# A change to a kernel

A Trainium2 kernel in raw Bass. Each change is traced through the code before it is run; then its result is given, and at the end why.

## The inputs

From the reference program:

~~~python
kernel_name = 'mk_xattn_seq_d1_seqx_r2_f32fa6'
~~~

The reference program's inputs, by name, type and shape:

~~~text
x: float32 [2, 2048, 640]
ctx_768: float32 [2, 128, 384]
L0_xattn_Wq: float32 [640, 640]
L0_xattn_Wk: float32 [384, 640]
L0_xattn_Wv: float32 [384, 640]
L0_xattn_Wq_ca: float32 [4, 640]
L0_xattn_Wk_ca: float32 [384, 640]
L0_xattn_Wv_ca: float32 [384, 640]
L0_xattn_Wout: float32 [640, 640]
L0_xattn_b_out: float32 [640]
~~~

## The kernel

This version passes the check below. Parts that the changes do not touch are left out, as marked.

~~~python
import numpy as np
import concourse.bass as bass
from concourse import mybir
from contextlib import ExitStack
F32, F32R = mybir.dt.float32, mybir.dt.float32r
ALU, ACT, AX = mybir.AluOpType, mybir.ActivationFunctionType, mybir.AxisListType
P = 128
B, S, H = 2, 2048, 640
NH, D = 8, 80
CAD = 384
NT = 4
NK = P - NT
SCALE = float(D) ** -0.5
TILES = S // P
KT = H // P
CT = CAD // P
SETS, R = 2, 4
SW = R * NK
BANK = 512
SLOTS = 32
HALF = H // 2
CHUNKS = TILES // 2
ORDER = (3, 0, 1, 2)
ES = R + 1
UNITS = CT * NH // 2
HALVES = (range(UNITS // 2), range(UNITS // 2, UNITS))
VW_ORDER = [12, 13, 14, 15] + list(range(12))
MXB = CHUNKS * UNITS
def gather_pairs():
    index = np.linspace(0, CAD - 1, S).astype(np.int64)
    assert (index == (np.arange(S) * (CAD - 1)) // (S - 1)).all()
    return [(i, c) for i in range(TILES)
            for c in range(index[i * P] // P, index[i * P + P - 1] // P + 1)]
def build(nc, x, ctx_in, wq, wk, wv, wqca, wkca, wvca, wout, bout, out):
    pairs = gather_pairs()
    ctx = ExitStack()
    with ctx:
        def sb(name, shape, dt=F32):
            return ctx.enter_context(nc.sbuf_tensor(name, shape, dt))
        def sem(name):
            return ctx.enter_context(nc.semaphore(name))
# ... lines 42 to 48 left out
        mm_hi = sb("mm_hi", [P, KT * SETS * BANK], F32R)
        mm_lo = sb("mm_lo", [P, KT * SETS * BANK], F32R)
# ... lines 51 to 72 left out
        with nc.sbuf_tensor("ex", [P, TILES, NH, NK], F32) as ex:
            pass
        with (nc.sbuf_tensor("wq_in", [P, KT, H], F32) as wq_in, nc.sbuf_tensor("wkv_in", [P, 4, CT, H], F32) as wkv_in,
              nc.sbuf_tensor("ctx_tok", [P, B, CAD], F32) as ctx_tok, nc.sbuf_tensor("ctxT", [P, CT, B, P], F32) as ctxT,
              nc.sbuf_tensor("ones_row", [1, P], F32) as ones_row, nc.sbuf_tensor("wqca_in", [NT, H], F32) as wqca_in):
            pass
        reserve_ex = sb("reserve_ex", [P, TILES * NH * NK])
        with nc.sbuf_tensor("hs1", [P, CT, NH, D], F32) as hs1:
            pass
        with nc.sbuf_tensor("e", [P, ES, CAD], F32) as e:
            pass
        with nc.sbuf_tensor("kv_next", [D, NH, 2, P], F32) as kv_next:
            pass
        xT_hi = sb("xT_hi", [P, 2, KT, P], F32R)
        xT_lo = sb("xT_lo", [P, 2, KT, P], F32R)
        with nc.sbuf_tensor("gT", [P, SETS, S], F32R) as gT:
            with nc.sbuf_tensor("aTm", [P, R, CAD], F32R) as aTm:
                pass
            with nc.sbuf_tensor("ns0", [D + 1, R, CAD], F32) as ns0:
                pass
        with nc.sbuf_tensor("ns1", [D + 1, R, CAD], F32) as ns1:
            pass
        with nc.sbuf_tensor("hs1T", [P, CT, KT, P], F32) as hs1T:
            pass
        probs = sb("probs", [P, 2, NH, P])
        pT_hi = sb("pT_hi", [P, 2, NH, P], F32R)
        pT_lo = sb("pT_lo", [P, 2, NH, P], F32R)
        res = sb("res", [P, 2, H])
        PS = ctx.enter_context(nc.psum_tensor("PS", [P, 8, BANK], F32))
        def flat(first, banks=2):
            return PS[:, first:first + banks, :].rearrange("p b n -> p (b n)")
        def scores_of(u):
            return PS[:, 4 + 2 * u:6 + 2 * u, :]
        def g_of(u):
            return scores_of(u)[:, :, SW:SW + R * NT].rearrange("p s (r t) -> p s r t", r=R)
        assert ES * CAD + 4 * R * (D + 1) <= 12 * HALF
        def e_half(half):
            return half[:, 0:ES * CAD].rearrange("p (r n) -> p r n", r=ES)
        def xb_half(half):
            return half[:, ES * CAD:ES * CAD + 4 * R * (D + 1)].rearrange("p (k n) -> p k n", k=4)
        def mm(half):
            return half[:, :].rearrange("p (k s n) -> p k s n", k=KT, s=SETS)
        def vw(half):
            return half[:, :].rearrange("p (h f n) -> p h f n", h=NH, f=2)
        def nsum_of(h):
            return (ns0, ns1)[h // R][:, h % R, :]
        def vw_bank(n):
            return {14: 2, 15: 3}.get(n, 6 + n % 2)
        wqT_kept = nc.dram_tensor("wqT_kept", (D, NH, H), F32, kind="Internal").ap()
        kv_kept = nc.dram_tensor("kv_kept", (D, NH, 2, P), F32, kind="Internal").ap()
        sel_made, mask_made, gs_set = sem("sel_made"), sem("mask_made"), sem("gs_set")
        ident0, ident_made = sem("ident0"), sem("ident_made")
        wca_ps, wca_made = sem("wca_ps"), sem("wca_made")
        ctx_in_s, wkv_in_s, wq_in_s, wout_in_s = sem("ctx_loaded"), [sem("wk_loaded"), sem("wv_loaded")], sem("wq_loaded"), sem("wout_loaded")
# ... lines 127 to 136 left out
        vw_ps, vwh_made, vwl_made = sem("vw_ps"), sem("vwh_made"), sem("vwl_made")
# ... lines 138 to 140 left out
        xh_made, xl_made, ehi_made, elo_made, elo3_made = (sem("xh_made"), sem("xl_made"), sem("ehi_made"), sem("elo_made"),
                                                           sem("elo3_made"))
# ... lines 143 to 146 left out
        gk_made, sT_ps, e_made, pv_done, eh3_made = sem("gk_made"), sem("sT_ps"), sem("e_made"), sem("pv_done"), sem("eh3_made")
# ... lines 148 to 152 left out
        stored = [sem("stored0"), sem("stored1")]
# ... lines 154 to 157 left out
        def _(sp):
            sp.dma_start(wqca_in[:, :], wqca).then_inc(stored[0], 16)
            sp.dma_start(wq_in[:, :, :], wq.rearrange("(j p) n -> p j n", p=P)).then_inc(wq_in_s, 16)
            sp.dma_start(ctx_tok[:, :, :], ctx_in.rearrange("b t n -> t b n")).then_inc(ctx_in_s, 16)
            for w, ready in ((wk, 0), (wkca, 1), (wv, 2), (wvca, 3)):
                sp.dma_start(wkv_in[:, ready], w.rearrange("(c p) n -> p c n", p=P)).then_inc(wkv_in_s[ready // 2], 16)
            sp.wait_ge(mask_made, 3)
            sp.dma_start(kv[D:D + 1, 0, 1, :], ones_row[:, :]).then_inc(stored[1], 16)
            sp.wait_ge(wqT_made, NH)
            sp.dma_start(wqT_kept, wh[0:D, :, :]).then_inc(kept, 16)
# ... lines 168 to 171 left out
                def load_x(i, u):
                    sp.dma_start(xin[:, u, :], x_rows[bass.ds(i * P + b * S, P), :]).then_inc(x_in[u], 16)
# ... lines 174 to 187 left out
                    def load_xb(kt, k):
                        sp.dma_start(xb[:, k, :, 0:D], x_rows[bass.ds(kt * P + b * S, P), s * R * D:(s + 1) * R * D]
                                     .rearrange("p (r d) -> p r d", r=R)).then_inc(xb_in[k], 16)
# ... lines 191 to 206 left out
                def store(i, u):
                    sp.wait_ge(res_made, i + (b * TILES + 2))
                    sp.dma_start(out_rows[bass.ds(i * P + b * S, P), :], res[:, u, :]).then_inc(stored[u], 16)
# ... lines 210 to 216 left out
            for u in range(2):
                sp.wait_ge(stored[u], 16 + B * TILES // 2 * 16)
            sp.wait_ge(kept, 32)
        @block.gpsimd
        def _(pool):
            nc.gpsimd.memset(one[:, :], 1.0).then_inc(ident0, 1)
            nc.gpsimd.memset(ident[:, :], 0.0).then_inc(ident0, 1)
            nc.gpsimd.memset(headmask[:, :, :], 1.0).then_inc(ident0, 1)
            pool.wait_ge(ident0, 3)
            nc.gpsimd.affine_select(out=ident[:, :], in_=ident[:, :], compare_op=ALU.not_equal, fill=1.0, base=0,
                                    pattern=[[-1, P]], channel_multiplier=1).then_inc(ident_made, 1)
            nc.gpsimd.affine_select(out=headmask[:, :, :], in_=headmask[:, :, :], compare_op=ALU.is_ge, fill=0.0, base=0,
                                    pattern=[[P, KT], [-D, NH]], channel_multiplier=1).then_inc(ident0, 1)
            pool.wait_ge(ident0, 4)
            nc.gpsimd.affine_select(out=headmask[:, :, :], in_=headmask[:, :, :], compare_op=ALU.is_gt, fill=0.0, base=D,
                                    pattern=[[-P, KT], [D, NH]], channel_multiplier=-1).then_inc(mask_made, 1)
            nc.gpsimd.memset(ones_row[:, :], 1.0).then_inc(mask_made, 1)
            pool.wait_ge(mask_made, 2)
            nc.gpsimd.memset(ones_row[:, NK:P], 0.0).then_inc(mask_made, 1)
            nc.gpsimd.memset(sel[:, :, :], 1.0).then_inc(sel_made, 1)
            pool.wait_ge(sel_made, 1)
            for n, (i, c) in enumerate(pairs):
                base = (CAD - 1) * P * i - (S - 1) * P * c
                nc.gpsimd.affine_select(out=sel[:, n, :], in_=sel[:, n, :], compare_op=ALU.is_ge, fill=0.0, base=base,
                                        pattern=[[CAD - 1, P]], channel_multiplier=-(S - 1)).then_inc(sel_made, 1)
            pool.wait_ge(sel_made, 1 + len(pairs))
            for n, (i, c) in enumerate(pairs):
                base = (CAD - 1) * P * i - (S - 1) * P * c
# ... lines 245 to 247 left out
            with pool.Fori(0, B) as b:
                def key_stack(s, kt, k):
                    nc.gpsimd.tensor_tensor(gk[:, k, :], gT[:, s, bass.ds(kt * P, P)].bitcast(F32),
                                            one[:, 0:1].broadcast_to([P, P]), ALU.mult).then_inc(gk_made, 1)
                def x_low(kt, k):
                    pool.wait_ge(xh_made, b * 2 * TILES + kt + 1)
                    nc.gpsimd.tensor_tensor(xb_half(mm_lo)[:, k, :], xb[:, k].rearrange("p r d -> p (r d)"),
                                            xb_half(mm_hi)[:, k, :].bitcast(F32), ALU.subtract).then_inc(xl_made, 1)
                def low3(kt, k):
                    at3 = R - 1 + k % 2
                    pool.wait_ge(eh3_made, b * 2 * TILES + kt + 1)
                    nc.gpsimd.tensor_tensor(e_half(mm_lo)[:, at3, :], e[:, at3, :], e_half(mm_hi)[:, at3, :].bitcast(F32),
                                            ALU.subtract).then_inc(elo3_made, 1)
                pool.wait_ge(gT_made, (b + 1) * TILES)
                key_stack(0, 0, 0)
                key_stack(0, 1, 1)
                x_low(0, 0)
                for s in range(SETS):
                    at = s * TILES
                    def step(kt, k, first=False, last=False):
                        if not (first and s == 0 and k < 2):
                            pool.wait_ge(sT_ps, b * 128 + at * 4 + kt * 4 + (4 * k - 4))
                        if last and k >= 2:
                            if s + 1 < SETS:
                                key_stack(s + 1, k - 2, k - 2)
                        else:
                            key_stack(s, kt + (k + 2), (k + 2) % 4)
                        if not (last and k == 3 and s + 1 == SETS):
                            x_low(kt + (at + k + 1), (k + 1) % 4)
                        low3(kt + (at + k), k)
                    for k in range(4):
                        step(0, k, first=True)
                    with pool.Fori(1, TILES // 4 - 1) as nkt:
# ... lines 281 to 283 left out
                    for k in range(4):
                        step(TILES - 4, k, last=True)
                pool.wait_ge(rinv_made, (b + 1) * TILES)
                pool.wait_ge(s2_ps, b + 1)
                def normalise(i, u, first=False):
                    nc.gpsimd.tensor_tensor(probs[:, u, :, 0:NK], ex[:, bass.ds(i, 1)].rearrange("p a h k -> p (a h) k"),
                                            rinv[:, bass.ds(i, 1), :].rearrange("p a h -> p (a h)").unsqueeze(2)
                                            .broadcast_to([P, NH, NK]), ALU.mult)
                    if first:
                        pool.wait_ge(p2x_made, b + 1)
                    nc.gpsimd.tensor_tensor(probs[:, u, :, NK:P], p2x[:, bass.ds(i, 1)].rearrange("p a h k -> p (a h) k"),
                                            one[:, 0:1].unsqueeze(2).broadcast_to([P, NH, NT]), ALU.mult).then_inc(probs_made, 1)
                normalise(0, 0, True)
                normalise(1, 1)
                with pool.Fori(1, TILES // 2) as ni:
                    i = ni * 2
                    for u in range(2):
                        pool.wait_ge(pT_ps, b * TILES + i + (u - 1))
                        normalise(i + u, u)
        @block.scalar
        def _(act):
            for h in range(NH):
                act.wait_ge(wqT_ps, h + 1)
                nc.scalar.activation(wh[0:D, h, :], flat(2 * (h % 2))[0:D, 0:H], ACT.Copy).then_inc(wqT_made, 1)
            with act.Fori(0, B) as b:
                for n in range(KT * SETS):
                    act.wait_ge(mm_ps, b * KT * SETS + n + 1)
                    nc.scalar.activation(mm(mm_hi)[:, n // 2, n % 2, 0:SW].rearrange("p (r k) -> p r k", r=R),
                                         PS[:, n % 4, :].rearrange("p (r k) -> p r k", r=R)[:, :, 0:NK],
                                         ACT.Copy).then_inc(mmh_made, 1)
                act.wait_ge(aTm_ps, b + 1)
                act.wait_ge(aTm_zero, b + 1)
                for r in range(R):
                    nc.scalar.activation(aTm[r * SLOTS:r * SLOTS + 16, r, :], PS[r * SLOTS:r * SLOTS + 16, 2, 0:CAD],
                                         ACT.Copy).then_inc(aTm_made, 1)
                def xT(i, u, ring=True):
                    act.wait_ge(xT_ps, b * TILES + i + 1)
                    if ring:
                        act.wait_ge(sc_ps, b * TILES + i + (-1))
                    nc.scalar.activation(xT_hi[:, u].rearrange("p k n -> p (k n)"), flat(0)[:, 0:H],
                                         ACT.Copy).then_inc(xTh_made, 1)
                def soft(i, u):
                    act.wait_ge(negmax_made, b * TILES + i + 1)
                    for h in range(NH):
                        last = nc.scalar.activation(
                            ex[:, bass.ds(i, 1), h, :].rearrange("p a k -> p (a k)"),
                            scores_of(u)[:, h // R, (h % R) * NK:(h % R + 1) * NK], ACT.Exp,
                            bias=negmax[:, u, h:h + 1], scale=SCALE, accum_out=sums[:, u, h:h + 1])
                    last.then_inc(exp_made, 1)
                def g(i):
                    act.wait_ge(gT_ps, b * TILES + i + 1)
                    nc.scalar.activation(gT[:, :, bass.ds(i * P, P)], PS[:, 1, P:P + SETS * P].rearrange("p (s n) -> p s n", s=SETS),
                                         ACT.Copy).then_inc(gT_made, 1)
# ... lines 337 to 352 left out
                g(TILES - 1)
                soft(TILES - 1, 1)
                def vw_high(*ns):
                    for n in ns:
                        act.wait_ge(vw_ps, b * 2 * NH + VW_ORDER.index(n) + 1)
                        nc.scalar.activation(vw(mm_hi)[:, n // 2, n % 2, :], PS[:, vw_bank(n), 0:HALF], ACT.Copy).then_inc(vwh_made, 1)
                vw_high(12, 13)
                for s in range(SETS):
                    act.wait_ge(aT_ps, b * SETS + 1 + s)
                    nc.scalar.activation(aT[:, s, :], PS[:, s, 0:CAD], ACT.Copy).then_inc(aT_made, 1)
                def x_high(kt, k):
                    act.wait_ge(xb_in[k], b * 128 + (kt - k) * 4 + 16)
                    nc.scalar.activation(xb_half(mm_hi)[:, k, :], xb[:, k].rearrange("p r d -> p (r d)"), ACT.Copy)\
                        .then_inc(xh_made, 1)
                def take_sums(s, r):
                    act.wait_ge(pv_done, b * 128 + s * 64 + (61 + r))
                    nc.scalar.activation(nsum_of(s * R + r), PS[0:D + 1, r, 0:CAD], ACT.Copy).then_inc(nsa_made, 1)
                def key_exps(kt, k, next_x=True, sums_too=False):
                    for n, r in enumerate(ORDER):
                        act.wait_ge(sT_ps, b * 128 + kt * 4 + (n + 1))
                        at = R - 1 + k % 2 if r == R - 1 else r
                        nc.scalar.activation(e[:, at, :], PS[:, 4 + r, 0:CAD], ACT.Exp, scale=SCALE).then_inc(e_made, 1)
                        if r == R - 1:
                            nc.scalar.activation(e_half(mm_hi)[:, at, :], PS[:, 4 + r, 0:CAD], ACT.Exp, scale=SCALE).then_inc(eh3_made, 1)
                        if sums_too and r in (0, 2):
                            take_sums(0, r)
                        if r == 1 and next_x:
                            x_high(kt + 1, (k + 1) % 4)
                vw_high(14, 15)
                x_high(0, 0)
                for s in range(SETS):
                    at = s * TILES
                    for k in range(4):
                        key_exps(at + k, k, sums_too=(s == 1 and k == 0))
                    with act.Fori(1, TILES // 4 - 1) as nkt:
                        kt = nkt * 4
                        for k in range(4):
                            key_exps(kt + (at + k), k)
                    for k in range(4):
                        key_exps(at + TILES - 4 + k, k, next_x=(k < 3 or s + 1 < SETS))
                for r in (0, 2):
                    take_sums(1, r)
                def hT(c):
                    act.wait_ge(hT_ps, b * CT + c + 1)
                    nc.scalar.activation(hs1T[:, c].rearrange("p k n -> p (k n)"), flat((4, 2, 4)[c])[:, 0:H],
                                         ACT.Copy).then_inc(hT_made, 1)
# ... lines 399 to 401 left out
                hT(1)
                vw_high(6, 7)
                hT(2)
                vw_high(8, 9)
                act.wait_ge(s2_made, b + 1)
                nc.scalar.activation(e2[:, :, :], s2[:, :, :], ACT.Exp, scale=SCALE).then_inc(e2_made, 1)
                vw_high(10, 11)
                def pT(i, u, ring=True):
                    act.wait_ge(pT_ps, b * TILES + i + 1)
                    if ring:
                        act.wait_ge(out_ps, b * TILES + i + (-1))
                    nc.scalar.activation(pT_hi[:, u].rearrange("p h n -> p (h n)"), flat(2 * u), ACT.Copy).then_inc(pTh_made, 1)
                pT(0, 0, False)
# ... lines 415 to 420 left out
        def _(dve):
# ... lines 422 to 435 left out
            dve.wait_ge(ctxT_ps, 1)
            nc.vector.tensor_copy(ctxT[:, :, :, :].rearrange("p c b n -> p (c b n)"), flat(4)[:, 0:B * CAD]).then_inc(ctxT_made, 1)
            dve.wait_ge(ctxT_made, 1)
            nc.vector.tensor_copy(caT[:, :, :, :], ctxT[:, :, :, NK:P].rearrange("p c b t -> p b c t")).then_inc(caT_made, 1)
# ... lines 440 to 444 left out
            with dve.Fori(0, B) as b:
# ... lines 446 to 448 left out
                def as_half(c, lo):
                    return as_[:, c, :, 0:16].rearrange("p h (a l t) -> p h a l t", a=2, l=2)[:, :, :, lo, :]
                def ca(c):
                    return caT[:, bass.ds(b, 1), c, :].rearrange("p a t -> p (a t)").unsqueeze(1).unsqueeze(1)\
                        .broadcast_to([P, NH, 2, NT])
# ... lines 454 to 473 left out
                def xT(i, u):
                    dve.wait_ge(xTh_made, b * TILES + i + 1)
                    nc.vector.tensor_tensor(xT_lo[:, u].rearrange("p k n -> p (k n)"), flat(0)[:, 0:H],
                                            xT_hi[:, u].bitcast(F32).rearrange("p k n -> p (k n)"), ALU.subtract).then_inc(xTl_made, 1)
                def gs_half(u, s, lo):
                    return gs[:, u, s * R:(s + 1) * R, 8 * lo:8 * lo + 8].rearrange("p r (a t) -> p r a t", a=2)
                def g_rep(u, s):
                    return g_of(u)[:, s].unsqueeze(2).broadcast_to([P, R, 2, NT])
                def soft(i, u, first=False):
# ... lines 483 to 496 left out
                    dve.wait_ge(gs_made, b * TILES + i + 1)
                    nc.vector.tensor_scalar(negmax[:, u, :], top[:, u, :], -SCALE, None, ALU.mult).then_inc(negmax_made, 1)
                def inv(i, u):
                    dve.wait_ge(exp_made, b * TILES + i + 1)
                    nc.vector.reciprocal(rinv[:, bass.ds(i, 1), :].rearrange("p a h -> p (a h)"), sums[:, u, :]).then_inc(rinv_made, 1)
                def units(chunk, ps, banks=2):
                    for p in ps:
                        dve.wait_ge(mx_ps, b * MXB + chunk * UNITS + p + 1)
                        nc.vector.tensor_reduce(mpart[:, bass.ds(chunk, 1), 2 * p:2 * p + 2].rearrange("p a n -> p (a n)"),
                                                PS[:, 2 + p % banks, :].rearrange("p (h n) -> p h n", h=2), AX.X, ALU.max)\
                            .then_inc(mx_made, 1)
# ... lines 508 to 532 left out
                dve.wait_ge(mpart_made, b + 1)
                nc.vector.tensor_scalar(as_[:, :, :, 16].bitcast(F32R), mraw[:, :, :], -1.0, None, ALU.mult).then_inc(asm_hi, 1)
                dve.wait_ge(asm_hi, b + 1)
                nc.vector.scalar_tensor_tensor(as_[:, :, :, 17].bitcast(F32R), mraw[:, :, :], -1.0, as_[:, :, :, 16],
                                               ALU.mult, ALU.subtract).then_inc(asm_made, 1)
                def vw_low(*ns):
                    for n in ns:
                        dve.wait_ge(vwh_made, b * 2 * NH + VW_ORDER.index(n) + 1)
                        nc.vector.tensor_tensor(vw(mm_lo)[:, n // 2, n % 2, :], PS[:, vw_bank(n), 0:HALF],
                                                vw(mm_hi)[:, n // 2, n % 2, :].bitcast(F32), ALU.subtract).then_inc(vwl_made, 1)
                vw_low(12, 13, 14, 15)
                def take_sums(s, r):
                    dve.wait_ge(pv_done, b * 128 + s * 64 + (61 + r))
                    nc.vector.tensor_copy(nsum_of(s * R + r), PS[0:D + 1, r, 0:CAD]).then_inc(nsd_made, 1)
                for s in range(SETS):
                    def high(kt, r):
                        dve.wait_ge(e_made, b * 128 + s * 64 + kt * 4 + (r + 2))
                        nc.vector.tensor_copy(e_half(mm_hi)[:, r, :], e[:, r, :]).then_inc(ehi_made, 1)
                    def low(kt, r):
                        dve.wait_ge(ehi_made, b * 96 + s * 48 + kt * 3 + (r + 1))
                        nc.vector.tensor_tensor(e_half(mm_lo)[:, r, :], e[:, r, :], e_half(mm_hi)[:, r, :].bitcast(F32),
                                                ALU.subtract).then_inc(elo_made, 1)
                    def exp_halves(kt, sums_too=False):
                        high(kt, 0)
                        low(kt, 0)
                        if sums_too:
                            take_sums(0, 1)
                        high(kt, 1)
                        high(kt, 2)
                        low(kt, 1)
                        low(kt, 2)
                        if sums_too:
                            take_sums(0, 3)
                    exp_halves(0, s == 1)
                    with dve.Fori(1, TILES) as kt:
                        exp_halves(kt)
                for r in (1, 3):
                    take_sums(1, r)
                def value_rows(c):
                    at = (0, 2, 0)[c]
                    ps = PS[:, at:at + 2, 0:R * (D + 1)].rearrange("p s (r d) -> p s r d", r=R)
                    dve.wait_ge(nT_ps, b * CT + c + 1)
                    nc.vector.reciprocal(rl[:, c, :].rearrange("p (s r) -> p s r", s=SETS), ps[:, :, :, D]).then_inc(rl_made, 1)
                    dve.wait_ge(rl_made, b * CT + c + 1)
                    for s in range(SETS):
                        last = nc.vector.tensor_tensor(hs1[:, c, s * R:(s + 1) * R, :], ps[:, s, :, 0:D],
                                                       rl[:, c, s * R:(s + 1) * R].unsqueeze(2).broadcast_to([P, R, D]), ALU.mult)
                    last.then_inc(hs1_made, 1)
# ... lines 581 to 589 left out
                dve.wait_ge(m2_made, b + 1)
                nc.vector.tensor_tensor(s2[:, :, :], sc2, m2[:, :].unsqueeze(2).broadcast_to([P, CT * NH, NT]), ALU.subtract).then_inc(s2_made, 1)
                dve.wait_ge(e2_made, b + 1)
                nc.vector.tensor_reduce(l2[:, :], e2[:, :, :], AX.X, ALU.add).then_inc(l2_made, 1)
                dve.wait_ge(l2_made, b + 1)
                nc.vector.reciprocal(r2[:, :], l2[:, :]).then_inc(r2_made, 1)
                dve.wait_ge(r2_made, b + 1)
                nc.vector.tensor_tensor(p2[:, :, :].rearrange("p c (h t) -> p (c h) t", t=NT), e2[:, :, :],
                                        r2[:, :].unsqueeze(2).broadcast_to([P, CT * NH, NT]), ALU.mult).then_inc(p2_made, 1)
                vw_low(10, 11)
                dve.wait_ge(p2x_ps, b + 1)
                nc.vector.tensor_copy(p2x[:, :, :, :].rearrange("p i h t -> p (i h t)"), PS[:, 1, :]).then_inc(p2x_made, 1)
                def pT(i, u):
                    dve.wait_ge(pTh_made, b * TILES + i + 1)
                    nc.vector.tensor_tensor(pT_lo[:, u].rearrange("p h n -> p (h n)"), flat(2 * u),
                                            pT_hi[:, u].bitcast(F32).rearrange("p h n -> p (h n)"), ALU.subtract).then_inc(pTl_made, 1)
                def add_x(i, u):
                    dve.wait_ge(out_ps, b * TILES + i + 1)
                    dve.wait_ge(x_in[u], b * TILES * 16 + (TILES // 2 + 1) * 16 + (i - u) * 8)
                    dve.wait_ge(stored[u], 16 + b * (TILES // 2) * 16 + (i - u) * 8)
                    nc.vector.tensor_tensor(res[:, u, :].rearrange("p (f n) -> p f n", f=2), PS[:, 4 + 2 * u:6 + 2 * u, 0:HALF],
                                            xin[:, u, :].rearrange("p (f n) -> p f n", f=2), ALU.add).then_inc(res_made, 1)
# ... lines 612 to 621 left out
        def _(pe):
            mul = nc.tensor.matmul
            pe.wait_ge(stored[0], 16)
            pe.wait_ge(ident_made, 1)
            for j in range(KT):
# ... lines 627 to 657 left out
            with pe.Fori(0, B) as b:
# ... lines 659 to 672 left out
                def xT(i, u, first=False):
                    pe.wait_ge(x_in[u], b * TILES * 16 + (i - u) * 8 + 16)
                    if not first:
                        pe.wait_ge(gT_made, b * TILES + i + (-2))
                    for j in range(KT):
                        last = nc.tensor.transpose(flat(0)[:, j * P:(j + 1) * P], xin[:, u, j * P:(j + 1) * P], ident[:, :])
                    last.then_inc(xT_ps, 1)
                def pair_scores(chunk, p, banks=2):
                    pe.wait_ge(mx_made, b * MXB + chunk * UNITS + max(min(p, 1) + 1, p + 3 - banks))
                    c, h = 2 * p // NH, 2 * p % NH
                    for k in range(2):
                        last = mul(PS[:, 2 + p % banks, k * 2 * P:(k + 1) * 2 * P], aTm[:, (h + k) % R, c * P:(c + 1) * P],
                                   gT[:, h // R, bass.ds(chunk * 2 * P, 2 * P)], start=True, stop=True)
                    last.then_inc(mx_ps, 1)
                def step(i, u, next_x=True, first=False, g=True, g_first=False, chunk=None, pairs=(), spaced=3):
                    if next_x:
                        xT(i + 1, 1 - u)
                    pe.wait_ge(xTl_made, b * TILES + i + 1)
                    if not first:
                        pe.wait_ge(exp_made, b * TILES + i + (-1))
                    done = 0
                    todo = list(pairs)
                    at = 31 - spaced * len(todo)
                    for j in range(KT):
                        for n, (l, rr) in enumerate(((xT_hi, mm_hi), (xT_hi, mm_lo), (xT_lo, mm_hi))):
                            for s in range(SETS):
                                last = mul(scores_of(u)[:, s, :], l[:, u, j, :], mm(rr)[:, j, s, :],
                                           start=(j == 0 and n == 0), stop=(j == KT - 1 and n == 2))
                                done += 1
                                if g and done == 20:
                                    if next_x:
                                        pe.wait_ge(xTl_made, b * TILES + i + 2)
                                    g_stack(i + (-1), 1 - u, first=g_first)
                                if todo and done >= at and (done - at) % spaced == 0:
                                    pair_scores(chunk, todo.pop(0))
                    last.then_inc(sc_ps, 1)
                    assert not todo
                def g_stack(i, u, first=False):
                    if not first:
                        pe.wait_ge(gT_made, b * TILES + i)
                    pe.wait_ge(gs_made, b * TILES + i + 1)
                    for s in range(SETS):
                        last = nc.tensor.transpose(PS[:, 1, P + s * P:P + (s + 1) * P],
                                                   gs[:, u, s * R:(s + 1) * R, :].rearrange("p r n -> p (r n)"), ident[:, :])
                    last.then_inc(gT_ps, 1)
# ... lines 718 to 735 left out
                for p in range(UNITS):
                    pair_scores(CHUNKS - 1, p, 4)
                def vw_product(*ns):
                    for n in ns:
                        h, f = n // 2, n % 2
                        if VW_ORDER.index(n) >= 2:
                            pe.wait_ge(vwl_made, b * 2 * NH + VW_ORDER.index(n) - 1)
                        rows = D + 1 if h == 0 else D
                        mul(PS[:, vw_bank(n), 0:HALF], kv[0:rows, h, 1, :], wh[0:rows, h, f * HALF:(f + 1) * HALF],
                            start=True, stop=True).then_inc(vw_ps, 1)
                pe.wait_ge(wout_in_s, (b + 1) * 32)
                pe.wait_ge(exp_made, (b + 1) * TILES)
                vw_product(12, 13)
                pe.wait_ge(asm_made, b + 1)
                for s in range(SETS):
                    for c in range(CT):
                        last = nc.tensor.transpose(PS[:, s, c * P:(c + 1) * P],
                                                   as_[:, c, s * R:(s + 1) * R, :].rearrange("p r n -> p (r n)"), ident[:, :])
                    last.then_inc(aT_ps, 1)
                vw_product(14, 15)
                pe.wait_ge(aT_made, (b + 1) * SETS)
                def sT(s, kt, k, r):
                    if r == R - 1:
                        pe.wait_ge(gk_made, b * 2 * TILES + s * TILES + kt + 1)
                    mul(PS[:, 4 + r, 0:CAD], gk[r * SLOTS:r * SLOTS + 18, k, :], aT[r * SLOTS:r * SLOTS + 18, s, :],
                        start=True, stop=True).then_inc(sT_ps, 1)
                def pv(s, kt, k, r, start=False, stop=False):
                    if r == 0:
                        pe.wait_ge(xl_made, b * 2 * TILES + s * TILES + kt + 1)
                    if r < R - 1:
                        pe.wait_ge(elo_made, b * 96 + s * 48 + kt * 3 + (r + 1))
                    else:
                        pe.wait_ge(elo3_made, b * 2 * TILES + s * TILES + kt + 1)
                    at = R - 1 + k % 2 if r == R - 1 else r
                    for n, (xx, ee) in enumerate(((mm_hi, mm_hi), (mm_lo, mm_hi), (mm_hi, mm_lo))):
                        last = mul(PS[0:D + 1, r, 0:CAD], xb_half(xx)[:, k, r * (D + 1):(r + 1) * (D + 1)], e_half(ee)[:, at, :],
                                   start=(start and n == 0), stop=(stop and n == 2))
                    last.then_inc(pv_done, 1)
                def key_tile(s, kt, k, start=False, stop=False):
                    def next_scores(r):
                        if not stop:
                            sT(s, kt + 1, (k + 1) % 4, r)
                        elif s + 1 < SETS:
                            sT(s + 1, 0, 0, r)
                    pe.wait_ge(eh3_made, b * 2 * TILES + s * TILES + kt + 1)
                    next_scores(R - 1)
                    for r in range(R):
                        if start and s:
                            if r % 2:
                                pe.wait_ge(nsd_made, b * R + (r + 1) // 2)
                            else:
                                pe.wait_ge(nsa_made, b * R + r // 2 + 1)
                        pv(s, kt, k, r, start, stop)
                        if r < R - 1:
                            next_scores(r)
                for r in ORDER:
                    sT(0, 0, 0, r)
                for s in range(SETS):
                    for kt in range(4):
                        key_tile(s, kt, kt, start=(kt == 0))
                    with pe.Fori(1, TILES // 4 - 1) as nkt:
                        kt = nkt * 4
                        for k in range(4):
                            key_tile(s, kt + k, k)
                    for k in range(4):
                        key_tile(s, TILES - 4 + k, k, stop=(k == 3))
                def sums_T(c):
                    for h in range(NH):
                        at = (h % R) * (D + 1)
                        last = nc.tensor.transpose(PS[:, (0, 2, 0)[c] + h // R, at:at + D + 1], nsum_of(h)[:, c * P:(c + 1) * P],
                                                   ident[0:D + 1, 0:D + 1])
                    last.then_inc(nT_ps, 1)
                def values_T(c):
                    pe.wait_ge(hs1_made, b * CT + c + 1)
                    for j in range(KT):
                        last = nc.tensor.transpose(flat((4, 2, 4)[c])[:, j * P:(j + 1) * P],
                                                   hs1[:, c].rearrange("p h d -> p (h d)")[:, j * P:(j + 1) * P], ident[:, :])
                    last.then_inc(hT_ps, 1)
# ... lines 814 to 828 left out
                for c in range(CT):
                    pe.wait_ge(hT_made, b * CT + c + 1)
                    for j in range(KT):
                        last = mul(PS[:, 0, c * 32:(c + 1) * 32], hs1T[:, c, j, :], wk2[:, j].rearrange("p h t -> p (h t)"),
                                   start=(j == 0), stop=(j == KT - 1))
                last.then_inc(s2_ps, 1)
                vw_product(10, 11)
                pe.wait_ge(sel_made, 1 + 2 * len(pairs))
                pe.wait_ge(p2_made, b + 1)
                for n, (i, c) in enumerate(pairs):
                    last = mul(PS[:, 1, i * 32:(i + 1) * 32], sel[:, n, :], p2[:, c, :],
                               start=(n == 0 or pairs[n - 1][0] != i), stop=(n + 1 == len(pairs) or pairs[n + 1][0] != i))
                last.then_inc(p2x_ps, 1)
                def pT(i, u, first=False):
                    pe.wait_ge(probs_made, b * TILES + i + 1)
                    if not first:
                        pe.wait_ge(pTl_made, b * TILES + i + (-1))
                    for h in range(NH):
                        last = nc.tensor.transpose(flat(2 * u)[:, h * P:(h + 1) * P], probs[:, u, h, :], ident[:, :])
                    last.then_inc(pT_ps, 1)
                def output(i, u, first=False):
                    pe.wait_ge(pTl_made, b * TILES + i + 1)
                    if not first:
                        pe.wait_ge(res_made, 1 + b * TILES + i + (-1))
                    for h in range(NH):
                        for n, (l, rr) in enumerate(((pT_hi, mm_hi), (pT_hi, mm_lo), (pT_lo, mm_hi))):
                            for f in range(2):
                                last = mul(PS[:, 4 + 2 * u + f, 0:HALF], l[:, u, h, :], vw(rr)[:, h, f, :],
                                           start=(h == 0 and n == 0), stop=(h == NH - 1 and n == 2))
                    last.then_inc(out_ps, 1)
                pe.wait_ge(p2x_made, b + 1)
                pT(0, 0, True)
                pT(1, 1, True)
                pe.wait_ge(vwl_made, (b + 1) * 2 * NH)
                output(0, 0, True)
                pT(2, 0)
# ... lines 865 to 873 left out
_INS = ['x', 'ctx_768', 'L0_xattn_Wq', 'L0_xattn_Wk', 'L0_xattn_Wv', 'L0_xattn_Wq_ca', 'L0_xattn_Wk_ca', 'L0_xattn_Wv_ca',
        'L0_xattn_Wout', 'L0_xattn_b_out']
def kernel(**inputs):
# ... lines 877 to 880 left out
    for name in _INS:
        a = np.ascontiguousarray(inputs[name])
        arrays[f"in_{name}"] = a
        args.append(nc.dram_tensor(f"in_{name}", a.shape, mybir.dt.from_np(a.dtype), kind="ExternalInput").ap())
    args.append(nc.dram_tensor("out_0", (B, S, H), F32, kind="ExternalOutput").ap())
# ... lines 886 to 889 left out
~~~

## The check

Each version is built for the chip and then run in the instruction-level simulator with its race detector on. The run must end, and the outputs must be finite and agree with the reference within bounds. A version can fail by a data race, a semaphore race, a deadlock, NaN or inf, wrong values, a read of memory that it has not written, or a refusal by the build. The simulator fills memory that was never written with NaN and refuses most reads of bytes that still belong to an earlier tile.

## Change 1, to the kernel above

~~~diff
--- before.py
+++ after.py
@@ -20,11 +20,11 @@
 SLOTS = 32
 HALF = H // 2
 CHUNKS = TILES // 2
-ORDER = (3, 0, 1, 2)
-ES = R + 1
+ES = 2 * R
+AHEAD = 6
 UNITS = CT * NH // 2
 HALVES = (range(UNITS // 2), range(UNITS // 2, UNITS))
-VW_ORDER = [12, 13, 14, 15] + list(range(12))
+VW_ORDER = [14, 15] + list(range(14))
 MXB = CHUNKS * UNITS
 def gather_pairs():
     index = np.linspace(0, CAD - 1, S).astype(np.int64)
@@ -79,8 +79,6 @@
         reserve_ex = sb("reserve_ex", [P, TILES * NH * NK])
         with nc.sbuf_tensor("hs1", [P, CT, NH, D], F32) as hs1:
             pass
-        with nc.sbuf_tensor("e", [P, ES, CAD], F32) as e:
-            pass
         with nc.sbuf_tensor("kv_next", [D, NH, 2, P], F32) as kv_next:
             pass
         xT_hi = sb("xT_hi", [P, 2, KT, P], F32R)
@@ -95,6 +93,8 @@
         with nc.sbuf_tensor("hs1T", [P, CT, KT, P], F32) as hs1T:
             pass
         probs = sb("probs", [P, 2, NH, P])
+        with nc.sbuf_tensor("e", [P, ES, CAD], F32) as e:
+            pass
         pT_hi = sb("pT_hi", [P, 2, NH, P], F32R)
         pT_lo = sb("pT_lo", [P, 2, NH, P], F32R)
         res = sb("res", [P, 2, H])
@@ -105,7 +105,7 @@
             return PS[:, 4 + 2 * u:6 + 2 * u, :]
         def g_of(u):
             return scores_of(u)[:, :, SW:SW + R * NT].rearrange("p s (r t) -> p s r t", r=R)
-        assert ES * CAD + 4 * R * (D + 1) <= 12 * HALF
+        assert ES * CAD + 4 * R * (D + 1) <= 14 * HALF
         def e_half(half):
             return half[:, 0:ES * CAD].rearrange("p (r n) -> p r n", r=ES)
         def xb_half(half):
@@ -117,7 +117,7 @@
         def nsum_of(h):
             return (ns0, ns1)[h // R][:, h % R, :]
         def vw_bank(n):
-            return {14: 2, 15: 3}.get(n, 6 + n % 2)
+            return 6 + n % 2
         wqT_kept = nc.dram_tensor("wqT_kept", (D, NH, H), F32, kind="Internal").ap()
         kv_kept = nc.dram_tensor("kv_kept", (D, NH, 2, P), F32, kind="Internal").ap()
         sel_made, mask_made, gs_set = sem("sel_made"), sem("mask_made"), sem("gs_set")
@@ -254,24 +254,25 @@
                     nc.gpsimd.tensor_tensor(xb_half(mm_lo)[:, k, :], xb[:, k].rearrange("p r d -> p (r d)"),
                                             xb_half(mm_hi)[:, k, :].bitcast(F32), ALU.subtract).then_inc(xl_made, 1)
                 def low3(kt, k):
-                    at3 = R - 1 + k % 2
+                    at3 = k % 2 * R + R - 1
                     pool.wait_ge(eh3_made, b * 2 * TILES + kt + 1)
                     nc.gpsimd.tensor_tensor(e_half(mm_lo)[:, at3, :], e[:, at3, :], e_half(mm_hi)[:, at3, :].bitcast(F32),
                                             ALU.subtract).then_inc(elo3_made, 1)
                 pool.wait_ge(gT_made, (b + 1) * TILES)
                 key_stack(0, 0, 0)
                 key_stack(0, 1, 1)
+                key_stack(0, 2, 2)
                 x_low(0, 0)
                 for s in range(SETS):
                     at = s * TILES
                     def step(kt, k, first=False, last=False):
-                        if not (first and s == 0 and k < 2):
-                            pool.wait_ge(sT_ps, b * 128 + at * 4 + kt * 4 + (4 * k - 4))
-                        if last and k >= 2:
+                        if not (first and s == 0 and k == 0):
+                            pool.wait_ge(sT_ps, b * 128 + at * 4 + kt * 4 + 4 * k)
+                        if last and k >= 1:
                             if s + 1 < SETS:
-                                key_stack(s + 1, k - 2, k - 2)
+                                key_stack(s + 1, k - 1, k - 1)
                         else:
-                            key_stack(s, kt + (k + 2), (k + 2) % 4)
+                            key_stack(s, kt + (k + 3), (k + 3) % 4)
                         if not (last and k == 3 and s + 1 == SETS):
                             x_low(kt + (at + k + 1), (k + 1) % 4)
                         low3(kt + (at + k), k)
@@ -356,7 +357,7 @@
                     for n in ns:
                         act.wait_ge(vw_ps, b * 2 * NH + VW_ORDER.index(n) + 1)
                         nc.scalar.activation(vw(mm_hi)[:, n // 2, n % 2, :], PS[:, vw_bank(n), 0:HALF], ACT.Copy).then_inc(vwh_made, 1)
-                vw_high(12, 13)
+                vw_high(14, 15)
                 for s in range(SETS):
                     act.wait_ge(aT_ps, b * SETS + 1 + s)
                     nc.scalar.activation(aT[:, s, :], PS[:, s, 0:CAD], ACT.Copy).then_inc(aT_made, 1)
@@ -367,23 +368,21 @@
                 def take_sums(s, r):
                     act.wait_ge(pv_done, b * 128 + s * 64 + (61 + r))
                     nc.scalar.activation(nsum_of(s * R + r), PS[0:D + 1, r, 0:CAD], ACT.Copy).then_inc(nsa_made, 1)
-                def key_exps(kt, k, next_x=True, sums_too=False):
-                    for n, r in enumerate(ORDER):
-                        act.wait_ge(sT_ps, b * 128 + kt * 4 + (n + 1))
-                        at = R - 1 + k % 2 if r == R - 1 else r
-                        nc.scalar.activation(e[:, at, :], PS[:, 4 + r, 0:CAD], ACT.Exp, scale=SCALE).then_inc(e_made, 1)
-                        if r == R - 1:
-                            nc.scalar.activation(e_half(mm_hi)[:, at, :], PS[:, 4 + r, 0:CAD], ACT.Exp, scale=SCALE).then_inc(eh3_made, 1)
-                        if sums_too and r in (0, 2):
-                            take_sums(0, r)
+                def key_exps(kt, k, next_x=True, sums_of=None):
+                    for r in range(R):
+                        act.wait_ge(sT_ps, b * 128 + kt * 4 + (r + 1))
+                        nc.scalar.activation(e[:, k % 2 * R + r, :], PS[:, 4 + r, 0:CAD], ACT.Exp, scale=SCALE).then_inc(e_made, 1)
                         if r == 1 and next_x:
                             x_high(kt + 1, (k + 1) % 4)
-                vw_high(14, 15)
+                        if sums_of is not None and r == (2, 0)[k]:
+                            take_sums(sums_of, (0, 2)[k])
+                    nc.scalar.activation(e_half(mm_hi)[:, k % 2 * R + R - 1, :], PS[:, 3 + R, 0:CAD], ACT.Exp, scale=SCALE)\
+                        .then_inc(eh3_made, 1)
                 x_high(0, 0)
                 for s in range(SETS):
                     at = s * TILES
                     for k in range(4):
-                        key_exps(at + k, k, sums_too=(s == 1 and k == 0))
+                        key_exps(at + k, k, sums_of=(0 if s and k < 2 else None))
                     with act.Fori(1, TILES // 4 - 1) as nkt:
                         kt = nkt * 4
                         for k in range(4):
@@ -405,7 +404,7 @@
                 vw_high(8, 9)
                 act.wait_ge(s2_made, b + 1)
                 nc.scalar.activation(e2[:, :, :], s2[:, :, :], ACT.Exp, scale=SCALE).then_inc(e2_made, 1)
-                vw_high(10, 11)
+                vw_high(10, 11, 12, 13)
                 def pT(i, u, ring=True):
                     act.wait_ge(pT_ps, b * TILES + i + 1)
                     if ring:
@@ -540,32 +539,35 @@
                         dve.wait_ge(vwh_made, b * 2 * NH + VW_ORDER.index(n) + 1)
                         nc.vector.tensor_tensor(vw(mm_lo)[:, n // 2, n % 2, :], PS[:, vw_bank(n), 0:HALF],
                                                 vw(mm_hi)[:, n // 2, n % 2, :].bitcast(F32), ALU.subtract).then_inc(vwl_made, 1)
-                vw_low(12, 13, 14, 15)
+                vw_low(14, 15)
                 def take_sums(s, r):
                     dve.wait_ge(pv_done, b * 128 + s * 64 + (61 + r))
                     nc.vector.tensor_copy(nsum_of(s * R + r), PS[0:D + 1, r, 0:CAD]).then_inc(nsd_made, 1)
                 for s in range(SETS):
-                    def high(kt, r):
-                        dve.wait_ge(e_made, b * 128 + s * 64 + kt * 4 + (r + 2))
-                        nc.vector.tensor_copy(e_half(mm_hi)[:, r, :], e[:, r, :]).then_inc(ehi_made, 1)
-                    def low(kt, r):
+                    def high(kt, u, r):
+                        dve.wait_ge(e_made, b * 128 + s * 64 + kt * 4 + (r + 1))
+                        nc.vector.tensor_copy(e_half(mm_hi)[:, u * R + r, :], e[:, u * R + r, :]).then_inc(ehi_made, 1)
+                    def low(kt, u, r):
                         dve.wait_ge(ehi_made, b * 96 + s * 48 + kt * 3 + (r + 1))
-                        nc.vector.tensor_tensor(e_half(mm_lo)[:, r, :], e[:, r, :], e_half(mm_hi)[:, r, :].bitcast(F32),
-                                                ALU.subtract).then_inc(elo_made, 1)
-                    def exp_halves(kt, sums_too=False):
-                        high(kt, 0)
-                        low(kt, 0)
-                        if sums_too:
-                            take_sums(0, 1)
-                        high(kt, 1)
-                        high(kt, 2)
-                        low(kt, 1)
-                        low(kt, 2)
-                        if sums_too:
-                            take_sums(0, 3)
-                    exp_halves(0, s == 1)
-                    with dve.Fori(1, TILES) as kt:
-                        exp_halves(kt)
+                        nc.vector.tensor_tensor(e_half(mm_lo)[:, u * R + r, :], e[:, u * R + r, :],
+                                                e_half(mm_hi)[:, u * R + r, :].bitcast(F32), ALU.subtract).then_inc(elo_made, 1)
+                    def exp_halves(kt, u, sums_of=None):
+                        high(kt, u, 0)
+                        if sums_of is not None and u == 1:
+                            take_sums(sums_of, 3)
+                        high(kt, u, 1)
+                        low(kt, u, 0)
+                        high(kt, u, 2)
+                        if sums_of is not None and u == 0:
+                            take_sums(sums_of, 1)
+                        low(kt, u, 1)
+                        low(kt, u, 2)
+                    for u in range(2):
+                        exp_halves(u, u, 0 if s else None)
+                    with dve.Fori(1, TILES // 2) as nkt:
+                        kt = nkt * 2
+                        for u in range(2):
+                            exp_halves(kt + u, u)
                 for r in (1, 3):
                     take_sums(1, r)
                 def value_rows(c):
@@ -596,7 +598,7 @@
                 dve.wait_ge(r2_made, b + 1)
                 nc.vector.tensor_tensor(p2[:, :, :].rearrange("p c (h t) -> p (c h) t", t=NT), e2[:, :, :],
                                         r2[:, :].unsqueeze(2).broadcast_to([P, CT * NH, NT]), ALU.mult).then_inc(p2_made, 1)
-                vw_low(10, 11)
+                vw_low(10, 11, 12, 13)
                 dve.wait_ge(p2x_ps, b + 1)
                 nc.vector.tensor_copy(p2x[:, :, :, :].rearrange("p i h t -> p (i h t)"), PS[:, 1, :]).then_inc(p2x_made, 1)
                 def pT(i, u):
@@ -745,17 +747,22 @@
                             start=True, stop=True).then_inc(vw_ps, 1)
                 pe.wait_ge(wout_in_s, (b + 1) * 32)
                 pe.wait_ge(exp_made, (b + 1) * TILES)
-                vw_product(12, 13)
+                vw_product(14, 15)
                 pe.wait_ge(asm_made, b + 1)
                 for s in range(SETS):
                     for c in range(CT):
                         last = nc.tensor.transpose(PS[:, s, c * P:(c + 1) * P],
                                                    as_[:, c, s * R:(s + 1) * R, :].rearrange("p r n -> p (r n)"), ident[:, :])
                     last.then_inc(aT_ps, 1)
-                vw_product(14, 15)
                 pe.wait_ge(aT_made, (b + 1) * SETS)
-                def sT(s, kt, k, r):
-                    if r == R - 1:
+                pe.wait_ge(vwl_made, b * 2 * NH + 2)
+                def sT(s, kt, k, r, first=False):
+                    if not first:
+                        if r < R - 1:
+                            pe.wait_ge(e_made, b * 128 + s * 64 + kt * 4 + (r - 3))
+                        else:
+                            pe.wait_ge(eh3_made, b * 2 * TILES + s * TILES + kt)
+                    if r == 0:
                         pe.wait_ge(gk_made, b * 2 * TILES + s * TILES + kt + 1)
                     mul(PS[:, 4 + r, 0:CAD], gk[r * SLOTS:r * SLOTS + 18, k, :], aT[r * SLOTS:r * SLOTS + 18, s, :],
                         start=True, stop=True).then_inc(sT_ps, 1)
@@ -766,30 +773,25 @@
                         pe.wait_ge(elo_made, b * 96 + s * 48 + kt * 3 + (r + 1))
                     else:
                         pe.wait_ge(elo3_made, b * 2 * TILES + s * TILES + kt + 1)
-                    at = R - 1 + k % 2 if r == R - 1 else r
                     for n, (xx, ee) in enumerate(((mm_hi, mm_hi), (mm_lo, mm_hi), (mm_hi, mm_lo))):
-                        last = mul(PS[0:D + 1, r, 0:CAD], xb_half(xx)[:, k, r * (D + 1):(r + 1) * (D + 1)], e_half(ee)[:, at, :],
-                                   start=(start and n == 0), stop=(stop and n == 2))
+                        last = mul(PS[0:D + 1, r, 0:CAD], xb_half(xx)[:, k, r * (D + 1):(r + 1) * (D + 1)],
+                                   e_half(ee)[:, k % 2 * R + r, :], start=(start and n == 0), stop=(stop and n == 2))
                     last.then_inc(pv_done, 1)
-                def key_tile(s, kt, k, start=False, stop=False):
-                    def next_scores(r):
-                        if not stop:
-                            sT(s, kt + 1, (k + 1) % 4, r)
-                        elif s + 1 < SETS:
-                            sT(s + 1, 0, 0, r)
-                    pe.wait_ge(eh3_made, b * 2 * TILES + s * TILES + kt + 1)
-                    next_scores(R - 1)
+                def key_tile(s, kt, k, start=False, left=TILES):
                     for r in range(R):
                         if start and s:
                             if r % 2:
                                 pe.wait_ge(nsd_made, b * R + (r + 1) // 2)
                             else:
                                 pe.wait_ge(nsa_made, b * R + r // 2 + 1)
-                        pv(s, kt, k, r, start, stop)
-                        if r < R - 1:
-                            next_scores(r)
-                for r in ORDER:
-                    sT(0, 0, 0, r)
+                        pv(s, kt, k, r, start, left == 1)
+                        dk, rr = (r + AHEAD) // R, (r + AHEAD) % R
+                        if dk < left:
+                            sT(s, kt + dk, (k + dk) % 4, rr)
+                        elif s + 1 < SETS:
+                            sT(s + 1, dk - left, (k + dk) % 4, rr)
+                for n in range(AHEAD):
+                    sT(0, n // R, n // R, n % R, n < R)
                 for s in range(SETS):
                     for kt in range(4):
                         key_tile(s, kt, kt, start=(kt == 0))
@@ -798,7 +800,7 @@
                         for k in range(4):
                             key_tile(s, kt + k, k)
                     for k in range(4):
-                        key_tile(s, TILES - 4 + k, k, stop=(k == 3))
+                        key_tile(s, TILES - 4 + k, k, left=4 - k)
                 def sums_T(c):
                     for h in range(NH):
                         at = (h % R) * (D + 1)
@@ -832,7 +834,7 @@
                         last = mul(PS[:, 0, c * 32:(c + 1) * 32], hs1T[:, c, j, :], wk2[:, j].rearrange("p h t -> p (h t)"),
                                    start=(j == 0), stop=(j == KT - 1))
                 last.then_inc(s2_ps, 1)
-                vw_product(10, 11)
+                vw_product(10, 11, 12, 13)
                 pe.wait_ge(sel_made, 1 + 2 * len(pairs))
                 pe.wait_ge(p2_made, b + 1)
                 for n, (i, c) in enumerate(pairs):
~~~

### Trace

1. The diff, hunk by hunk.
 - Constants: `ORDER` goes, `ES` 5 to 8, `AHEAD = 6` is new, `VW_ORDER` starts with 14, 15.
 - SBUF declarations: `e` leaves its place before `kv_next` and now follows `probs`, ahead of `pT_hi`.
 - The size assert becomes `14 * HALF`; `vw_bank` becomes banks 6 and 7 only.
 - Pool: `low3` slot, a third initial `key_stack`, new `sT_ps` waits.
 - ACT: `vw_high` lists; `key_exps` in r order, `e` in two sets of four slots, `take_sums` spread over two tiles.
 - DVE: `vw_low` lists; `high`, `low`, `exp_halves` with parity `u`, the loop in pairs.
 - PE: `vw_product` lists; `sT` gains waits on `e_made` and `eh3_made`; `key_tile` issues scores six ahead.

2. Halves. A half of `mm_hi` is 5*2*512 = 5120 floats. `e_half` takes 8*384 = 3072 and `xb_half` 4*4*81 = 1296, together 4368. `vw` 14 starts at 14*320 = 4480, so 14 and 15 survive the key loop. `vw` 12 starts at 3840, inside the area, and it is now made after the loop. The halves fit.

3. `vw` banks. Products 14 and 15 go to banks 6 and 7, the banks of `sT` r = 2 and 3. The added `pe.wait_ge(vwl_made, b * 2 * NH + 2)` stands before the first `sT`, so both are drained. Later products wait on `vwl_made` index - 1, which frees the same bank. Products 10 to 13 have indices 12 to 15, and `output` waits for `(b + 1) * 2 * NH`. Closed.

4. Score ring. `sT(kt, r)` waits for `e_made` at 4kt + r - 3, which is tile kt-1's r; for r = 3 it waits for `eh3_made` at kt, covering the second Exp that reads bank 7. First trip: scores 0 to 5 are issued, `first` for n < 4, and n = 4 (kt 1, r 0) waits for 1. Last trip: `left = 1` gives `dk` 1 or 2, so `sT(1, 0 or 1)`. The counts agree.

5. `e` slots by parity. Tile kt+2's score rr follows pv number 4kt + rr + 2. For rr = 2 that is pv(kt+1, 0), so pv(kt, rr) has been issued and its `elo_made` or `elo3_made` wait has passed. ACT's rewrite behind `sT_ps` is therefore ordered after DVE, Pool and PE readers of that slot. The Trainium skill states that matmuls complete in program order on TensorE. Closed within `e`.

6. `gk` and `xb` rings. `key_stack(kt + 3)` refills the slot of kt-1 and waits for 4kt scores, all of kt-1. `x_high(kt + 1)` comes after score 4kt+1, issued after pv 4kt-5, which is pv(kt-2, 3); the slot's old user is kt-3. Both hold. Progress: three stacks are ready before scores need tile 2, and step 0 makes tile 3, so no cycle appears.

7. `take_sums`. ACT's tile 16 r = 2 needs `sT(1,0,2)`, issued after pv(0,15,0), and then waits for that same pv at 61. DVE's sums wait for 62 and 64 in the same fashion. No cycle.

8. Where does `e` now live? Tensors in a closed `with ... pass` release their bytes, and the next allocation starts on them; `reserve_ex` exists to hold `ex`'s bytes for that reason. Let G be the address after `xT_lo`. `gT` [P, 2, 2048] takes G to G+16384. `aTm` and `ns0` are nested inside it, so they start at G+16384; `ns0` takes 4*384*4 = 6144 bytes, to G+22528. After release, `ns1`, `hs1T` and `probs` all start at G. `probs` is 2*8*128*4 = 8192 bytes, so `e` starts at G+8192 and, at 8*384*4 = 12288 bytes, ends at G+20480.

9. Does `e` meet live bytes there? `gT[:, 1, :]` is G+8192 to G+16384: it lies wholly under slots 0 to 5 of `e`. `ns0` from G+16384 meets the end of slot 5 and slots 6 and 7. The former place was at `xT_hi`: 7680 bytes within 10240 bytes of `xT_hi` plus `xT_lo`, below G and dead in the key loop.

10. Who still reads `gT` set 1? `key_stack(s + 1, k - 1, k - 1)` at the end of set 0, and set 1's steps for tiles 0 to 12, read `gT[:, s, bass.ds(kt * P, P)]`. Yet ACT's first `key_exps` writes `e[:, 0, :]`, bytes G+8192 to G+9728, which are set 1's key columns 0 to 383. Nothing copies set 1 elsewhere first.

11. Is the overlap ordered? At last-step kt = 12, k = 1, Pool waits for `sT_ps` 48 + 4 = 52 and then reads `gT[:, 1, 0:128]`, G+8192 to G+8704. ACT writes slot 0 for tile 14 after `sT_ps` reaches 57. `sT(0, 14, .)` needs `gk_made` 15, made at Pool's step for tile 11, so neither side waits for the other. Tile 12's write of slot 0 needs only 49 scores; `sT_ps` 52 does not say ACT has finished that Exp. The read and writes are unordered.

12. `ns0` likewise: DVE's `take_sums(0, 1)` writes G+17920 to G+19456, inside slots 6 and 7, on partitions 0 to 80. ACT writes tile 17's `e` slots 6 and 7 behind `sT_ps` 71 and 72. Later trips then overwrite the sums before `sums_T` reads them. Even on a lucky schedule values would be destroyed: set 1's keys would be exponentials.

13. The other overlay is with `pT_hi` and half of `pT_lo`. Those writes come after `pT_ps`, behind PE's waits on `elo_made` and `elo3_made`, and the next batch's `e` writes follow PE's scores. That part is ordered.

14. Forecast: the new rings and counts hold, but the moved `e` lies on `gT` set 1 and `ns0`. Wrong values follow on any schedule, yet the run has a race detector, and the unordered ACT writes against Pool's `gT` reads near the end of set 0 should be reported first.

Verdict before the run: it fails with a data race (chance of passing: 5 in 100).

### Result

The version read memory that it had not written, or went out of bounds.

~~~text
RuntimeError: Attempt to read data for sbuf tensor gT (id: 49) accessed memory that's potentially conflicting with
  - e (line 96, 
~~~

## Trying a fix

Steps 8 to 10 found this fault. The message names `gT` as read and `e` as the conflicting owner: the moved `e` starts at G+8192, on set 1 of `gT`. Its last part is cut after "line 96". The repair must also keep `e` off `ns0` (step 12) and off `ns1`.

~~~diff
--- before.py
+++ after.py
@@ -80,20 +80,19 @@
         with nc.sbuf_tensor("hs1", [P, CT, NH, D], F32) as hs1:
             pass
+        with nc.sbuf_tensor("e", [P, ES, CAD], F32) as e:
+            with nc.sbuf_tensor("gT", [P, SETS, S], F32R) as gT:
+                with nc.sbuf_tensor("aTm", [P, R, CAD], F32R) as aTm:
+                    pass
+                with nc.sbuf_tensor("ns0", [D + 1, R, CAD], F32) as ns0:
+                    pass
+            with nc.sbuf_tensor("ns1", [D + 1, R, CAD], F32) as ns1:
+                pass
+            with nc.sbuf_tensor("hs1T", [P, CT, KT, P], F32) as hs1T:
+                pass
         with nc.sbuf_tensor("kv_next", [D, NH, 2, P], F32) as kv_next:
             pass
         xT_hi = sb("xT_hi", [P, 2, KT, P], F32R)
         xT_lo = sb("xT_lo", [P, 2, KT, P], F32R)
-        with nc.sbuf_tensor("gT", [P, SETS, S], F32R) as gT:
-            with nc.sbuf_tensor("aTm", [P, R, CAD], F32R) as aTm:
-                pass
-            with nc.sbuf_tensor("ns0", [D + 1, R, CAD], F32) as ns0:
-                pass
-        with nc.sbuf_tensor("ns1", [D + 1, R, CAD], F32) as ns1:
-            pass
-        with nc.sbuf_tensor("hs1T", [P, CT, KT, P], F32) as hs1T:
-            pass
         probs = sb("probs", [P, 2, NH, P])
-        with nc.sbuf_tensor("e", [P, ES, CAD], F32) as e:
-            pass
         pT_hi = sb("pT_hi", [P, 2, NH, P], F32R)
         pT_lo = sb("pT_lo", [P, 2, NH, P], F32R)
~~~

`e` now starts with `xT_hi` and ends at G+2048, where `gT`, `ns1` and `hs1T` begin; `ns0` ends at G+24576, where `res` starts, so the peak stays G+29696. `e` shares bytes only with `hs1`, `kv_next`, `xT_hi`, `xT_lo` and the start of `probs`, idle in the key loop and ordered through PE's waits. The shifted overlays add a little of `pT_lo` under `gT`. Left-out orderings of `aTm` and `kv_next` remain the risk, so passing is likely but not certain. Chance of passing: 86 in 100.

The patched version passed the check.

The run confirms that `e`, kept clear of `gT` and the sums, passes the check; the patched version was not run on a chip. The patch cures the fault by placement, adds no wait and keeps the change's rings. It gives up room in the overlay: `ns0` now ends exactly at `res`. The run does not single out the `ns0` part, since both overlaps went together. The forecast's "idle in the key loop" rests, for `kv_next`, on left-out lines.

## Why change 1 failed

The deciding rule comes from the check: most reads of bytes that another tensor has since taken are refused. The read refused is likely set 1's first `key_stack`; Pool's earlier `low3` waits on `eh3_made`, so the first writes to `e` precede it on every schedule. Before the change, placement below G protected the keys, not a wait.

A chip would be harmed too (not run): by the code, set 1's keys become exponentials.

The trace in hindsight. Steps 8 to 10 found the overlap with the right numbers. Step 14 went wrong: "the unordered ACT writes against Pool's `gT` reads near the end of set 0 should be reported first". It assumed the race detector would speak before the refusal of a read, which the check names.

Step 11 fed that error. It weighed tiles 12 and 14 only, and said "`sT_ps` 52 does not say ACT has finished that Exp". That is true of that wait alone, but Pool's preceding `low3(12, 0)` waits for `eh3_made` 13, and ACT raises that after all of tile 12's writes; the Trainium skill calls ScalarE's queue strict FIFO. So the writes of tiles 0 to 12 came before the read, and step 11's closing "The read and writes are unordered" is false of tile 12. Tile 14's write of slot 0 is unordered with it, a possible race behind the refusal that this run shows.

Step 12's second overlap, `ns0` under slots of `e`, is real by the arithmetic, though no run showed it alone; the patched version lacks it. Step 13's "The other overlay" leaves out `aTm`, which starts with `ns0` at G+16384 and so lay under the same slots of `e`. Its last printed read, in `pair_scores`, comes before the key loop; its zeroing for the next batch is on left-out lines.

To carry over. When an overlay declaration moves, recompute its byte range against every buffer still to be read. If waits already place an overwrite before the read, forecast a refused read ahead of a race, unless another overwrite, unordered with the read, runs first.
